# A change to a kernel

A Trainium2 kernel in raw Bass. Each change is traced through the code before it is run; then its result is given, and at the end why.

## The inputs

From the reference program:

~~~python
kernel_name = 'mk_metaformer_d2_conv_nchw256_r4_a02302'
~~~

The reference program's inputs, by name, type and shape:

~~~text
x: float32 [16, 64, 16, 16]
L0_conv_ca_w1: float32 [4, 64]
L0_conv_ca_b1: float32 [4]
L0_conv_ca_w2: float32 [64, 4]
L0_conv_ca_b2: float32 [64]
L0_conv_sa_w: float32 [1, 64, 3, 3]
L0_conv_sa_b: float32 [1]
L0_conv_tp_w1: float32 [4, 64]
L0_conv_tp_b1: float32 [4]
L0_conv_tp_w2: float32 [1, 4]
L0_conv_tp_b2: float32 [1]
L0_ffn_router_w: float32 [8, 64]
L0_ffn_w1: float32 [8, 64, 64]
L0_ffn_b1: float32 [8, 64]
L0_ffn_w2: float32 [8, 64, 64]
L0_ffn_b2: float32 [8, 64]
L1_conv_Wq: float32 [128, 64]
L1_conv_bq: float32 [128]
L1_conv_Wk: float32 [16, 64]
L1_conv_bk: float32 [16]
L1_conv_Wv: float32 [16, 64]
L1_conv_bv: float32 [16]
L1_conv_Wo: float32 [64, 128]
L1_conv_bo: float32 [64]
L1_ffn_Wr: float32 [64, 8]
L1_ffn_br: float32 [8]
L1_ffn_W1: float32 [8, 64, 64]
L1_ffn_b1: float32 [8, 64]
L1_ffn_g1: float32 [8, 64]
L1_ffn_be1: float32 [8, 64]
L1_ffn_m1: float32 [8, 64]
L1_ffn_v1: float32 [8, 64]
L1_ffn_W2: float32 [8, 64, 64]
L1_ffn_b2: float32 [8, 64]
L1_ffn_g2: float32 [8, 64]
L1_ffn_be2: float32 [8, 64]
L1_ffn_m2: float32 [8, 64]
L1_ffn_v2: float32 [8, 64]
L1_ffn_Wo: float32 [8, 64, 64]
L1_ffn_bo: float32 [8, 64]
~~~

## The kernel

This version passes the check below. Parts that the changes do not touch are left out, as marked.

~~~python
from contextlib import ExitStack
import numpy as np
import concourse.bass as bass
from concourse import mybir
F32 = mybir.dt.float32
F32R = mybir.dt.float32r
F16 = mybir.dt.float16
BF16 = mybir.dt.bfloat16
ALU = mybir.AluOpType
ACT = mybir.ActivationFunctionType
AX_X = mybir.AxisListType.X
P = 128
C = 64
B, H, W = 16, 16, 16
N = H * W
HALVES = 2
BH = B // HALVES
COLS = BH * N
Q = 512
NQ = COLS // Q
CR = 4
PARTS = 3
TAPS = 9
E = 8
PAIRS = E // 2
# ... lines 26 to 52 left out
STEPS = NQ * PAIRS
# ... lines 54 to 76 left out
def metaformer_kernel(nc, x_dram, weights_dram, out_dram):
    ctx = ExitStack()
    with ctx:
        def sb(name, shape, dt=F32):
            return ctx.enter_context(nc.sbuf_tensor(name, shape, dt))
        def sem(name):
            return ctx.enter_context(nc.semaphore(name))
        WT = sb("weights", [P, NCOL])
        def w(name, rows=slice(0, P), cols=None):
            a, b = AT[name]
            if cols is not None:
                a, b = a + cols.start, a + cols.stop
            return WT[rows, a:b]
        X = sb("x_resid", [P, COLS])
        HID = sb("hidden_of_all_tokens", [P, BH * COLS])
        QX, QT, SW, REL, AB, SQ, XC, RS = (HID[:, i * COLS:(i + 1) * COLS] for i in range(BH))
        T = sb("x_normed", [P, COLS])
# ... lines 94 to 96 left out
        U = sb("gated_x", [P, COLS])
# ... lines 98 to 129 left out
        both = sb("order_statistics", [P, 2])
# ... lines 131 to 140 left out
        ident16 = sb("ident_bf16", [P, P], BF16)
        B2 = sb("b2_parts", [P, PARTS, HALVES * C], BF16)
        b2_rest = sb("b2_rest", [P, HALVES * C])
        rows32 = sb("share_rows", [P, E * C + HALVES * C])
        TILES = B * N // P
        logits = sb("logits", [P, TILES, E])
        best = sb("best_logit", [P, TILES])
        second = sb("second_logit", [P, TILES])
        is_best = sb("is_best", [P, TILES, E])
        is_second = sb("is_second", [P, TILES, E])
        key = sb("tie_key", [P, TILES, E])
        key_max = sb("tie_key_max", [P, TILES])
        lead = sb("share_lead", [P, TILES])
        share1 = sb("best_share", [P, TILES])
        share2 = sb("second_share", [P, TILES])
        combine = sb("combine", [P, TILES, E])
        rest = sb("combine_rest", [P, TILES, E])
        combine3 = sb("combine_parts", [P, TILES, C], BF16)
        CT = sb("combine_rows", [P, COLS], BF16)
# ... lines 160 to 170 left out
        kmax = sb("key_max", [P, HALVES])
# ... lines 172 to 180 left out
        bq_parts = sb("bq_parts", [P, PARTS, P], BF16)
# ... lines 182 to 184 left out
        bn_c = sb("bn_shift", [P, 2 * PAIRS])
# ... lines 186 to 188 left out
        c2 = sb("bn_shift2", [P, E])
        neg_c2 = sb("bn_shift2_negated", [P, E])
        c2_rows = sb("bn_shift2_rows", [P, PAIRS, E])
# ... lines 192 to 196 left out
        fT = sb("f_weights_rows", [E, N])
        f_rest = sb("f_weights_rest", [P, 2, E])
        f_parts = sb("f_weights_parts", [P, 2, PARTS * E], BF16)
        fT3 = sb("f_weights_parts_rows", [PARTS * E, N], BF16)
        FW = SW.rearrange("p (e n) -> p e n", e=E)
        FB = REL[:, 0:N]
# ... lines 203 to 205 left out
        PS = ctx.enter_context(nc.psum_tensor("ps", [P, 8, Q], F32))
# ... lines 207 to 209 left out
        ln_taken, rs_ready, t_ready = sem("ln_taken"), sem("rs_ready"), sem("t_ready")
# ... lines 211 to 217 left out
        zeroed, taps_ready, taps_out, th_out, shifted_in = sem("zeroed"), sem("taps_ready"), sem("taps_out"), sem("th_out"), sem("shifted_in")
        rel_ready, rel_out, sw_ready, sw_out = sem("rel_ready"), sem("rel_out"), sem("sw_ready"), sem("sw_out")
        pooled_ready, ca_ready, ca1_out, cw_ready = (sem(n) for n in ("pooled_ready", "ca_ready", "ca1_out", "cw_ready"))
        u_ready, comp_ready = sem("u_ready"), sem("complement_ready")
        thr_ready, dve_counted, act_counted, counted = sem("thr_ready"), sem("dve_counted"), sem("act_counted"), sem("counted")
        chain_v, chain_g = sem("vector_chain"), sem("gpsimd_chain")
# ... lines 224 to 229 stand in the diff
        hs_ready, w2_done = sem("hs_ready"), sem("w2_done")
        y_taken, top_used = sem("y_taken"), sem("top_used")
        kb_in, bq_in, bq_zeroed, bq_split, bq_stacked = (sem(n) for n in ("kb_in", "bq_in", "bq_zeroed", "bq_split", "bq_stacked"))
        mask4_ready = sem("mask4_ready")
        k_ready, kmax_ready, kb_chain, ek_exp, ek_ready = (sem(n) for n in ("k_ready", "kmax_ready", "kb_chain", "ek_exp", "ek_ready"))
        krec_ready, v_ready, v_out, kt_ready, kt_out = (sem(n) for n in ("krec_ready", "v_ready", "v_out", "kt_ready", "kt_out"))
# ... lines 236 to 239 left out
        bn_chain, bn_rs, fl_ready, fl_chain, fe_ready, fw_ready = (sem(n) for n in ("bn_chain", "bn_rs", "fl_ready", "fl_chain", "fe_ready", "fw_ready"))
# ... lines 241 to 244 left out
        c2_ready, c2_out = sem("c2_ready"), sem("c2_out")
# ... lines 246 to 250 left out
        diff_ready, mask_ready, gated_ready, x1_ready = sem("diff_ready"), sem("mask_ready"), sem("gated_ready"), sem("x1_ready")
        out_done = sem("out_done")
        def cols(q, n=Q):
            return slice(q * n, (q + 1) * n)
# ... lines 255 to 258 left out
        class Chain:
# ... lines 260 to 264 left out
            def wait(self):
                self.eng.wait_ge(self.s, self.n)
# ... lines 267 to 273 left out
        def ln_pe_center(pe, n, q, x_wait):
            x_wait(q)
            pe.matmul(PS[:, center_bank(n, q)], w("center"), X[:, cols(q)], start=True, stop=True).then_inc(xc_ready, 1)
        def ln_pe_var(pe, n, q):
            pe.wait_ge(sq_ready, 4 * n + q + 1)
            if 4 * n + q >= 2:
                pe.wait_ge(ln_taken, 4 * n + q - (n < 3))
# ... lines 281 to 284 left out
        def ln_act_rstd(act, n, q, eps_col):
            act.wait_ge(var_ready, 4 * n + q + 1)
            if n:
                act.wait_ge(t_ready, 4 * n)
            act.activation(RS[:, cols(q)], PS[:, var_bank(n, q)], ACT.Ln, bias=w("eps", cols=slice(eps_col, eps_col + 1))).then_inc(ln_taken, 1)
            act.wait_ge(ln_taken, 4 * n + q + 1)
            act.activation(RS[:, cols(q)], RS[:, cols(q)], ACT.Exp, scale=-0.5).then_inc(rs_ready, 1)
        def ln_dve_copy(dve, n, q):
            dve.wait_ge(xc_ready, 4 * n + q + 1)
            if n:
                dve.wait_ge(t_ready, 4 * n)
            dve.tensor_copy(XC[:, cols(q)], PS[:, center_bank(n, q)]).then_inc(xc_copied, 1)
        def ln_dve_scale(dve, n, q, t_free=None):
# ... lines 298 to 301 left out
            dve.tensor_tensor(T[:, cols(q)], XC[:, cols(q)], RS[:, cols(q)], ALU.mult).then_inc(t_ready, 1)
# ... lines 303 to 310 left out
                ln_act_rstd(act, n, q, eps_col)
        def pair(name, p, n=P, rows=slice(0, P)):
            return w(name, rows, slice(p * n, (p + 1) * n))
        LO, HI = slice(0, C), slice(C, P)
        def keep_clock(pe, ap, bank, n):
            for _ in range(n):
# ... lines 317 to 329 stand in the diff
        def tile_of(i, banks):
            return PS[:, banks[i % len(banks)]]
        @block.sync
        def _(sp):
            x_v = x_dram.rearrange("(h b) c y x -> h c b (y x)", h=HALVES)
            sp.dma_start(WT[:, 0:FIRST], weights_dram[:, 0:FIRST]).then_inc(w_in, 16)
            for q in range(NQ):
                sp.dma_start(X[0:C, cols(q)].rearrange("c (b n) -> c b n", n=N), x_v[0, :, 2 * q:2 * q + 2]).then_inc(x_in[q], 16)
# ... lines 338 to 340 left out
            for own, other in ((LO, HI), (HI, LO)):
                sp.dma_start(wo_other[own, :], weights_dram[other, a:b]).then_inc(wo_in, 16)
            a = AT["kv_bias"][0]
            with nc.allow_non_contiguous_dma(reason="a column of biases"):
# ... lines 345 to 349 left out
            with nc.allow_non_contiguous_dma(reason="a column of biases turned into rows"):
                for h in range(HALVES):
                    for k in range(PARTS):
                        sp.dma_start(bq_rows[C * h + k:C * h + k + 1, :], weights_dram[:, a:a + 1].rearrange("p o -> o p")).then_inc(bq_in, 16)
            a, b = AT["sel"][0], AT["b2"][0]
            for h in range(HALVES):
                for k in range(PARTS):
# ... lines 357 to 360 left out
            for b in range(BH):
# ... lines 362 to 364 left out
                sp.dma_start(QT[g:g + HALVES * GROUP, :].rearrange("j (c n) -> j c n", c=C // GROUP), AB[:, b * N:(b + 1) * N]).then_inc(q_in, 16)
# ... lines 366 to 372 left out
            for h in range(HALVES):
                for k in range(PARTS):
# ... lines 375 to 377 left out
            for u in range(NQ):
                sp.wait_ge(x4_ready, 2 * u + 2)
                for h in range(HALVES):
                    sp.dma_start(o_v[h, :, 2 * u:2 * u + 2], X[h * C:(h + 1) * C, cols(u)].rearrange("c (b n) -> c b n", n=N)).then_inc(out_done, 16)
            sp.wait_ge(out_done, 16 * HALVES * NQ)
        @block.tensor
        def _(pe):
# ... lines 385 to 389 left out
            for q in range(NQ + 3):
# ... lines 391 to 396 left out
                if q >= 3:
                    pe.wait_ge(xc_copied, NQ)
                    pe.wait_ge(t_ready, q - 2)
                    pe.matmul(PS[0:40, 4 + q - 3], w("tap_th"), T[:, cols(q - 3)], start=True, stop=True).then_inc(taps_ready, 1)
# ... lines 401 to 454 left out
            pe.wait_ge(ln_taken, NQ)
# ... lines 456 to 495 left out
            for q in range(NQ + 1):
                if q < NQ:
                    pe.wait_ge(gated_ready, q + 1)
                    pe.matmul(PS[:, center_bank(1, q)], w("center"), U[:, cols(q)], start=False, stop=True, skip_group_check=True).then_inc(xc_ready, 1)
                if q >= 1:
                    ln_pe_var(pe, 1, q - 1)
            pe.wait_ge(late_in, 16)
# ... lines 503 to 511 stand in the diff
                if p == 0:
                    pe.wait_ge(t_ready, NQ + u + 1)
                if s >= 2:
                    pe.wait_ge(gelu_done, 2 * (s - 1))
                for h, rows in enumerate((LO, HI)):
                    z = tile_of(2 * s + h, Z_BANK)
# ... lines 518 to 570 stand in the diff
            for q in range(NQ + 1):
                if q < NQ:
                    ln_pe_center(pe, 2, q, lambda q: pe.wait_ge(y_taken, q + 1))
                if q >= 1:
                    ln_pe_var(pe, 2, q - 1)
            def queries(u):
# ... lines 577 to 580 left out
                for h, rows in enumerate((LO, HI)):
                    pe.matmul(PS[:, query_bank(2 * u + h)].rearrange("p (k c) -> p k c", c=P), ones16[rows, :], BQ[rows, :].unsqueeze(1).to_broadcast([C, 4, P]),
                              start=True, stop=False, skip_group_check=True)
                for k in range(4):
                    for h, rows in enumerate((LO, HI)):
                        last = pe.matmul(PS[:, query_bank(2 * u + h), cols(k, P)], T[rows, cols(4 * u + k, P)], w("wq", rows, cols(h, P)),
# ... lines 587 to 594 left out
            def attend(u):
# ... lines 596 to 598 left out
                for b in range(2):
                    for h in range(HALVES):
                        last = pe.matmul(PS[cols(h, C), 6 + u % 2, cols(b, N)], MB[:, h, 2 * u + b], QS[:, (2 * u + h) % 4, cols(b, N)], start=True, stop=True)
                last.then_inc(a_ready, 1)
            pe.wait_ge(bq_stacked, 16 * HALVES * PARTS)
            for q in range(NQ):
                pe.wait_ge(t_ready, 2 * NQ + q + 1)
# ... lines 606 to 609 left out
                for b in (2 * q, 2 * q + 1):
                    j = b % 4
                    last = pe.matmul(PS[32 * j:32 * j + 32, 6 + b // 4, 0:N], w("wkv", cols=slice(0, 32)), T[:, cols(b, N)], start=True, stop=True)
# ... lines 613 to 616 left out
            pe.wait_ge(ln_taken, 3 * NQ)
# ... lines 618 to 620 left out
            pe.wait_ge(c2_ready, 3)
# ... lines 622 to 702 left out
            def f_mid(s):
# ... lines 704 to 708 left out
                w2 = W2S[:, cols(p, C)]
# ... lines 710 to 773 left out
        def _(act):
# ... lines 775 to 787 left out
            act.wait_ge(zeroed, 1)
            for q in range(NQ):
                act.wait_ge(taps_ready, q + 1)
                act.activation(TH[32:40, cols(q)], PS[32:40, 4 + q], ACT.Relu, bias=w("tp_b1", slice(32, 40))).then_inc(th_out, 1)
                act.activation(padded_maps(PADDED[:, LEAD:LEAD + FLAT], q), maps(PS[0:18, 4 + q]), ACT.Copy).then_inc(taps_out, 1)
# ... lines 793 to 795 left out
            def channel_hidden(_):
                act.wait_ge(ca_ready, 1)
                act.activation(ca_h[:, :], PS[0:8, 3, 0:BH], ACT.Relu, bias=w("ca_b1", slice(0, 8)), scale=1.0 / N).then_inc(ca1_out, 1)
# ... lines 799 to 816 left out
            def full_below(n):
# ... lines 818 to 821 left out
                with nc.allow_low_precision(reason="whole numbers up to 2048"):
                    act.activation(SQ[:, 0:COLS - first], QT[:, first:COLS], ACT.Sigmoid, bias=at[:, n + 1:n + 2], scale=-1.0,
# ... lines 824 to 837 left out
            act.activation(SQ[:, :], QT[:, :], ACT.Sigmoid, bias=low[:, 0:1], scale=-1.0,
# ... lines 839 to 844 left out
            with act.If(act.value_load(fail_int[0:1, 0:1], min_val=0, max_val=P * P) > 0):
# ... lines 846 to 849 left out
                with nc.allow_low_precision(reason="whole numbers up to 2048"):
                    act.activation(SQ[:, :], QT[:, :], ACT.Sigmoid, bias=thr_top[:, 0:1], scale=-1.0,
                                   accum_out=counts[:, 1:2]).then_inc(top_counted, 1)
            for q in range(NQ):
                act.wait_ge(diff_ready, 2 * q + 2)
                act.activation(AB[:, cols(q)], AB[:, cols(q)], ACT.Sigmoid, scale=10.0 / SCALE).then_inc(mask_ready, 1)
# ... lines 856 to 860 left out
            act.activation(bn_a[:, :], bn_a[:, :], ACT.Exp, scale=-0.5).then_inc(bn_rs, 1)
            ln_act(act, 1, 1)
            act.preload_act_table(ACT.Gelu)
            def moe_gelu(s):
                p = s % PAIRS
# ... lines 866 to 885 stand in the diff
                act.wait_ge(q_ready, i // HALVES + 1)
                if i >= 4:
                    act.wait_ge(qt_ready, i - 3)
                act.activation(QB[:, i % 4], PS[:, query_bank(i)], ACT.Copy).then_inc(q_copied, 1)
            def queries_exp(i):
                act.wait_ge(qsub_ready, i + 1)
                act.activation(QB[:, i % 4], QB[:, i % 4], ACT.Exp).then_inc(qexp_ready, 1)
            def queries_store(i):
# ... lines 894 to 896 left out
                act.activation(QS[:, i % 4], PS[:, 4 + i % 2], ACT.Copy).then_inc(qs_ready, 1)
            def keys_exp(g):
                act.wait_ge(kb_chain, 2 * g + 2)
                act.activation(EK[:, cols(g, N)], PS[:, 6 + g, 0:N], ACT.Exp, bias=kbias[:, g:g + 1], accum_out=ksum[:, g:g + 1]).then_inc(ek_exp, 1)
            def keys_out(g):
                act.wait_ge(kt_ready, g + 1)
                act.activation(KT[:, cols(g, N)], PS[:, 6 + g, 0:N], ACT.Copy).then_inc(kt_out, 1)
            def mixes_out(h):
                act.wait_ge(mb_ready, h + 1)
                act.activation(MB[:, h], PS[:, 6 + h].rearrange("p (b c) -> p b c", b=BH), ACT.Copy).then_inc(mb_out, 1)
# ... lines 907 to 913 left out
            act.activation(V[:, :], PS[:, 3], ACT.Copy).then_inc(v_out, 1)
# ... lines 915 to 920 left out
            act.activation(CTX[:, :], PS[0:32, 2, 0:N], ACT.Identity, bias=vb[:, 0:1]).then_inc(cx_out, 1)
# ... lines 922 to 944 left out
            def f_h1(s):
# ... lines 946 to 951 left out
                for t in (2 * s, 2 * s + 1):
                    act.activation(h1_tile(t), tile_of(t, Z1_BANK), ACT.Relu, bias=bn_c[:, p:p + 1], scale=bn_a[:, p:p + 1]).then_inc(h1_ready, 1)
            act.wait_ge(bn_chain, 5)
# ... lines 955 to 959 left out
            for g in (1, 3):
                act.wait_ge(fb_ready, (2, 5)[g // 2])
                act.activation(FW[:, 2 * g:2 * g + 2], PS[:, Y2_BANK[1]].rearrange("p (g n) -> p g n", g=2), ACT.Copy).then_inc(fw_act, 1)
                if g == 1:
                    act.wait_ge(fb_ready, 3)
                    act.activation(FB[:, :], PS[:, Z2_BANK[2], 0:N], ACT.Copy).then_inc(fb_out, 1)
# ... lines 966 to 969 left out
        def _(dve):
# ... lines 971 to 1074 left out
            pick.wait()
            pick(dve.scalar_tensor_tensor(XC[:, :], QT[:, :], high[:, 0:1], QT[:, :], ALU.is_lt, ALU.mult))
            pick.wait()
            pick(dve.max(kept[:, :], XC[:, :]))
            pick.wait()
# ... lines 1080 to 1082 left out
            pick.wait()
            pick(dve.tensor_tensor(kept[:, :], kept[:, :], below[:, :], ALU.max))
            pick.wait()
            dve.tensor_tensor(spread[:, 0:GROUP * KEPT].rearrange("p (g k) -> p g k", k=KEPT), w("mask8").unsqueeze(2).to_broadcast([P, GROUP, KEPT]),
                              kept[:, :].unsqueeze(1).to_broadcast([P, GROUP, KEPT]), ALU.mult).then_inc(pick_ready, 1)
# ... lines 1088 to 1092 left out
            pick.wait()
            pick(dve.tensor_reduce(ranks[:, :], less, AX_X, ALU.add))
            pick.wait()
            for n in range(2):
                pick(dve.scalar_tensor_tensor(picked[:, n], ranks[:, :], aim[:, n:n + 1], kept[:, :], ALU.is_le, ALU.mult))
            pick.wait()
            pick(dve.reduce_max(picked1[:, :], picked[:, :, :], AX_X))
            pick.wait()
            dve.tensor_tensor(spread2[:, :, :], w("mask8").unsqueeze(1).to_broadcast([P, 2, GROUP]),
                              picked1[:, :].unsqueeze(2).to_broadcast([P, 2, GROUP]), ALU.mult).then_inc(pick_ready, 1)
            pick(dve.tensor_scalar(fail0[:, :], aim[:, 0:1], 0.0, None, ALU.is_lt))
            pick.wait()
            pick(dve.tensor_tensor(fail0[:, :], fail0[:, :], PS[:, 1, GROUP * KEPT + 1:GROUP * KEPT + 2], ALU.add))
            dve.wait_ge(pick_spread, 2)
            pick(dve.reduce_max(both[:, :], PS[:, 2, 0:2 * GROUP].rearrange("p (s j) -> p s j", s=2), AX_X))
            pick.wait()
            dve.scalar_tensor_tensor(fail[:, :], both[:, 1:2], TOP, fail0[:, :], ALU.is_ge, ALU.add).then_inc(pick_ready, 1)
            pick(dve.tensor_scalar(gt[:, :], both[:, 0:1], W_LOW, None, ALU.mult))
            pick.wait()
# ... lines 1112 to 1115 left out
            pick.wait()
            with dve.If(dve.value_load(fail_int[0:1, 0:1], min_val=0, max_val=P * P) > 0):
# ... lines 1118 to 1123 left out
                dve.tensor_tensor_reduce(out=XC[:, :], in0=XC[:, :], in1=QX[:, :], scale=1.0, scalar=0.0, op0=ALU.mult, op1=ALU.max,
# ... lines 1125 to 1128 left out
                dve.reduce_max(above[:, :], PS[:, 1, 0:8], AX_X).then_inc(chain_v, 1)
# ... lines 1130 to 1132 left out
                dve.tensor_scalar(flag[:, :], PS[:, 0, 1:2], C * N - RANK + 1.5, None, ALU.is_lt).then_inc(chain_v, 1)
                dve.wait_ge(chain_v, 6)
                dve.tensor_tensor(upper[:, :], upper[:, :], thr[:, :], ALU.subtract).then_inc(chain_v, 1)
# ... lines 1136 to 1148 left out
            for q in range(NQ + 1):
                if q < NQ:
                    for b in (2 * q, 2 * q + 1):
                        c = cols(b, N)
                        dve.scalar_tensor_tensor(AB[:, c], REL[:, c], neg_gt[:, b:b + 1], AB[:, c], ALU.mult, ALU.add).then_inc(diff_ready, 1)
                if q >= 1:
# ... lines 1155 to 1215 stand in the diff
            for s, rows in enumerate((LO, HI)):
                dve.tensor_tensor(W2S[rows, :].rearrange("p (g c) -> p g c", c=C), PS[rows, 6, 0:PAIRS * C].rearrange("p (g c) -> p g c", c=C),
                                  w("f_w2", rows).rearrange("p (g s c) -> p g s c", s=HALVES, c=C)[:, :, s], ALU.mult).then_inc(w2s_ready, 1)
            def keys_max(g):
                dve.wait_ge(k_ready, g + 1)
                dve.reduce_max(kmax[:, g:g + 1], PS[:, 6 + g, 0:N], AX_X).then_inc(kmax_ready, 1)
# ... lines 1222 to 1226 left out
            def keys_scale(g):
# ... lines 1228 to 1230 left out
                dve.tensor_scalar(EK[:, cols(g, N)], EK[:, cols(g, N)], krec[:, g:g + 1], None, ALU.mult).then_inc(ek_ready, 1)
            def by_head(ap):
                return ap.rearrange("p (g d) -> p g d", d=KD)
            def queries_max(i):
# ... lines 1235 to 1237 left out
                dve.reduce_max(qmax[:, i % 4], by_head(QB[:, i % 4]), AX_X).then_inc(qmax_ready, 1)
            def queries_sum(i):
                dve.wait_ge(qexp_ready, i + 1)
                dve.tensor_reduce(qsum[:, i % 2], by_head(QB[:, i % 4]), AX_X, ALU.add).then_inc(qsum_ready, 1)
# ... lines 1242 to 1245 left out
            def attn_add(u):
                dve.wait_ge(a_ready, u + 1)
                dve.scalar_tensor_tensor(X[:, cols(u)], PS[:, 6 + u % 2], w("bo"), X[:, cols(u)], ALU.add, ALU.add).then_inc(x3_ready, 1)
            for q in range(NQ + 2):
                if q < NQ:
                    ln_dve_copy(dve, 2, q)
                if q >= 2:
                    ln_dve_scale(dve, 2, q - 2, lambda _: dve.wait_ge(x_added, NQ))
# ... lines 1254 to 1308 left out
            def f_scale(s):
# ... lines 1310 to 1313 left out
                for t, e in ((2 * s, 2 * p), (2 * s + 1, 2 * p + 1)):
                    dve.scalar_tensor_tensor(HW[:, t % PAIRS].rearrange("p (b n) -> p b n", n=N), tile_of(t, Z2_BANK).rearrange("p (b n) -> p b n", n=N),
                                             neg_c2[:, e:e + 1], FW[:, e].unsqueeze(1).to_broadcast([P, 2, N]), ALU.max, ALU.mult).then_inc(hw_ready, 1)
            def f_add(u):
                dve.wait_ge(wo_done, PAIRS * (u + 1))
                dve.wait_ge(bias_added, 2 * u + 2)
                dve.tensor_tensor(X[:, cols(u)], PS[:, Y2_BANK[0]], X[:, cols(u)], ALU.add).then_inc(x4_ready, 1)
                dve.wait_ge(x4_ready, 2 * u + 1)
                dve.tensor_tensor(X[:, cols(u)], PS[:, Y2_BANK[1]], X[:, cols(u)], ALU.add).then_inc(x4_ready, 1)
# ... lines 1323 to 1326 left out
            f.wait()
            dve.tensor_copy(f_parts[:, :, E:2 * E], f_rest[:, :, :]).then_inc(part_ready, 1)
            dve.wait_ge(part_ready, 2)
            dve.tensor_tensor(f_parts[:, :, 2 * E:3 * E], f_rest[:, :, :], f_parts[:, :, E:2 * E], ALU.subtract).then_inc(part_ready, 1)
            dve.wait_ge(t3_ready, 1)
            dve.tensor_copy(fT3[:, :], PS[0:PARTS * E, 5].bitcast(BF16)[:, 0:N]).then_inc(t3_out, 1)
            dve.wait_ge(ft_ready, 1)
            dve.tensor_copy(fT[:, :], PS[0:E, Z2_BANK[2], 0:N]).then_inc(ft_out, 1)
# ... lines 1335 to 1345 left out
        def _(pool):
            pool.memset(PADDED[:, :], 0.0).then_inc(zeroed, 1)
# ... lines 1348 to 1350 left out
            pool.memset(combine3[:, :, :], 0.0).then_inc(zeroed, 1)
# ... lines 1352 to 1360 left out
            pool.wait_ge(parts_in, 16 * 2 * HALVES * PARTS)
            b2_rows = rows32[:, E * C:]
            pool.tensor_copy(ident16[:, :], w("ident"))
            pool.tensor_tensor(half_ident[:, :], w("ident", cols=LO), w("ident", cols=HI), ALU.add)
            pool.tensor_copy(SEL[:, :], rows32[:, 0:E * C])
            pool.tensor_copy(B2[:, 0], b2_rows).then_inc(parts_chain, 1)
            pool.wait_ge(parts_chain, 1)
            pool.tensor_tensor(b2_rest[:, :], b2_rows, B2[:, 0], ALU.subtract).then_inc(parts_chain, 1)
            pool.wait_ge(parts_chain, 2)
            pool.tensor_copy(B2[:, 1], b2_rest[:, :]).then_inc(parts_chain, 1)
            pool.wait_ge(parts_chain, 3)
            pool.tensor_tensor(B2[:, 2], b2_rest[:, :], B2[:, 1], ALU.subtract).then_inc(parts_ready, 1)
            pool.wait_ge(late_in, 16)
            pool.tensor_tensor(head_mask4[:, :], w("head_mask", cols=LO), w("head_mask", cols=HI), ALU.add).then_inc(mask4_ready, 1)
            pool.wait_ge(bq_in, 16 * HALVES * PARTS)
# ... lines 1376 to 1378 left out
            pool.tensor_tensor(bq_rest[:, :], bq_rows[:, :], bq_parts[:, 0], ALU.subtract).then_inc(bq_split, 1)
# ... lines 1380 to 1382 left out
            pool.tensor_tensor(bq_parts[:, 2], bq_rest[:, :], bq_parts[:, 1], ALU.subtract).then_inc(bq_split, 1)
            pool.wait_ge(cw_ready, 1)
            pool.wait_ge(t_ready, NQ)
            for q in range(NQ):
                pool.tensor_tensor(U[:, cols(q)].rearrange("p (b n) -> p b n", n=N), T[:, cols(q)].rearrange("p (b n) -> p b n", n=N),
                                   CW[:, 2 * q:2 * q + 2].unsqueeze(2).to_broadcast([P, 2, N]), ALU.mult).then_inc(chain_g, 1)
            for q in range(NQ):
                pool.wait_ge(chain_g, q + 1)
                pool.wait_ge(sw_out, q + 1)
# ... lines 1392 to 1403 stand in the diff
            pool.wait_ge(bn_chain, 2)
            pool.tensor_tensor(a2_diag[:, :, :], half_ident[:, :].unsqueeze(1).to_broadcast([P, PAIRS, C]),
                               bn_a[:, PAIRS:].unsqueeze(2).to_broadcast([P, PAIRS, C]), ALU.mult).then_inc(bn_chain, 1)
            pool.tensor_tensor(bn_c[:, :], bn_c[:, :], bn_a[:, :], ALU.mult).then_inc(bn_chain, 1)
            pool.wait_ge(bn_chain, 4)
# ... lines 1409 to 1414 stand in the diff
                ln_pool_square(pool, 2, q)
            def queries_sub(i):
                pool.wait_ge(qmax_ready, i + 1)
                q3 = QB[:, i % 4].rearrange("p (g d) -> p g d", d=KD)
                pool.tensor_tensor(q3, q3, qmax[:, i % 4].unsqueeze(2).to_broadcast([P, 32, KD]), ALU.subtract).then_inc(qsub_ready, 1)
            def queries_norm(i):
                pool.wait_ge(qrec_ready, i + 1)
                q3 = QB[:, i % 4].rearrange("p (g d) -> p g d", d=KD)
                pool.tensor_tensor(q3, q3, qrec[:, i % 4].unsqueeze(2).to_broadcast([P, 32, KD]), ALU.mult).then_inc(qn_ready, 1)
# ... lines 1424 to 1434 left out
            for b in range(BH):
                pool.tensor_tensor(X[:, cols(b, N)], X[:, cols(b, N)], FB[:, :], ALU.add).then_inc(bias_added, 1)
def pack_weights(v):
    a = np.zeros((P, NCOL), np.float32)
    def put(name, rows, value, cols=slice(None)):
        lo, hi = AT[name]
        a[rows, lo:hi][:, cols] = value
# ... lines 1442 to 1451 left out
    for h, rows in enumerate(half):
        put("center", rows, eye - 1 / C, slice(h * C, (h + 1) * C))
        put("mean", rows, 1 / C, slice(h * C, (h + 1) * C))
        put("tap_th", rows, v["L0_conv_sa_w"].reshape(C, TAPS), slice(h * TAPS, (h + 1) * TAPS))
        put("tap_th", rows, v["L0_conv_tp_w1"].T, slice(32 + h * CR, 32 + (h + 1) * CR))
        put("tp_b1", slice(32 + h * CR, 32 + (h + 1) * CR), v["L0_conv_tp_b1"][:, None])
        put("tp_w2", slice(32 + h * CR, 32 + (h + 1) * CR), v["L0_conv_tp_w2"].T, slice(h * C, (h + 1) * C))
        put("tap_sum", slice(h * TAPS, (h + 1) * TAPS), 1.0, slice(h * C, (h + 1) * C))
        put("ca_w1", rows, v["L0_conv_ca_w1"].T, slice(h * CR, (h + 1) * CR))
# ... lines 1461 to 1493 left out
    for e in range(E):
        rows = half[e % 2]
# ... lines 1496 to 1509 left out
~~~

## The check

Each version is built for the chip and then run in the instruction-level simulator with its race detector on. The run must end, and the outputs must be finite and agree with the reference within bounds. A version can fail by a data race, a semaphore race, a deadlock, NaN or inf, wrong values, a read of memory that it has not written, or a refusal by the build. The simulator fills memory that was never written with NaN and refuses most reads of bytes that still belong to an earlier tile.

## Change 1, to the kernel above

~~~diff
--- before.py
+++ after.py
@@ -224,6 +224,7 @@
         tail_ready, top_counted, tail_spread = sem("tail_ready"), sem("top_counted"), sem("tail_spread")
         gt_ready, gt_spread = sem("gt_ready"), sem("gt_spread")
         parts_chain, parts_ready = sem("parts_chain"), sem("parts_ready")
+        logits_copied = sem("logits_copied")
         logits_ready, lead_ready, tanh_ready, combine_ready = sem("logits_ready"), sem("lead_ready"), sem("tanh_ready"), sem("combine_ready")
         ct_ready, ct_out, x_added = sem("ct_ready"), sem("ct_out"), sem("x_added")
         z_ready, gelu_done, cb_ready = sem("z_ready"), sem("gelu_done"), sem("cb_ready")
@@ -317,13 +318,13 @@
                 pe.matmul(PS[:, bank, 0:N], ap[:, 0:P], ap[:, 0:N], start=True, stop=True)
         WARM = 6
         SW_BANK = (1, 0)
-        LOGIT_BANK = (0, 1)
-        TURN_BANK = (2, 0)
+        LOGIT_BANK = ((0, 1), (3, 2))
         Z_BANK = (4, 5, 6, 7)
-        CB_BANK = (2, 0, 1)
-        Y_BANK = 3
-        AHEAD = 10
-        SHARES_AT = 6
+        CB_BANK = (0, 1, 2)
+        Y_BANK = (3, 3, 4, 3)
+        AHEAD = 8
+        SHARES_AT = 3
+        TURNED = 8
         Z1_BANK = (0, 1, 2)
         Z2_BANK = (3, 6, 7)
         Y2_BANK = (4, 5)
@@ -503,9 +504,11 @@
             pe.wait_ge(sw_out, NQ)
             def route(q):
                 pe.wait_ge(t_ready, NQ + q + 1)
+                if q == 2:
+                    pe.wait_ge(ln_taken, 2 * NQ)
                 for j in range(4 * q, 4 * q + 4):
                     for h, rows in enumerate((LO, HI)):
-                        last = pe.matmul(PS[:, LOGIT_BANK[h], cols(j, E)], T[rows, cols(j, P)], w("router", rows), start=True, stop=True)
+                        last = pe.matmul(PS[:, LOGIT_BANK[q // 2][h], cols(j % 8, E)], T[rows, cols(j, P)], w("router", rows), start=True, stop=True)
                 last.then_inc(logits_ready, 1)
             def moe_up(s):
                 u, p = s // PAIRS, s % PAIRS
@@ -518,53 +521,75 @@
                     for e, out in ((2 * p, LO), (2 * p + 1, HI)):
                         last = pe.matmul(z[out], pair("w1", e, C, rows), T[rows, cols(u)], start=True, stop=True)
                 last.then_inc(z_ready, 1)
+            def share_bank(t):
+                return CB_BANK[(t + (t >= 2 * TURNED)) % 3]
             def moe_share(s):
                 u, p = s // PAIRS, s % PAIRS
-                if p == 0 and u % 2 == 0:
-                    pe.wait_ge(ct_out, u // 2 + 1)
+                if s in (0, TURNED):
+                    pe.wait_ge(ct_out, s // TURNED + 1)
+                if s == 0:
+                    pe.wait_ge(logits_copied, 2 * HALVES)
                 for h, rows in enumerate((LO, HI)):
-                    if 2 * s + h >= 3:
-                        pe.wait_ge(hs_ready, 2 * s + h - 2)
-                    cb = tile_of(2 * s + h, CB_BANK)
+                    t = 2 * s + h
+                    if t >= 3:
+                        pe.wait_ge(hs_ready, t - (1 if t in (2 * TURNED, 2 * TURNED + 1) else 2))
+                    cb = PS[:, share_bank(t)]
                     for e, out in enumerate((LO, HI)):
                         last = pe.matmul(cb[out], SEL[rows, cols(2 * p + e, C)], CT[rows, cols(u)], start=True, stop=True)
                     last.then_inc(cb_ready, 1)
+            def moe_turn(g):
+                pe.wait_ge(combine_ready, 3 * g + 3)
+                if g == 0:
+                    pe.wait_ge(parts_ready, 1)
+                    pe.wait_ge(ln_taken, 2 * NQ)
+                else:
+                    pe.wait_ge(hs_ready, 2 * TURNED - 2)
+                bank = (CB_BANK[0], CB_BANK[2 * TURNED % 3])[g]
+                for j in range(8):
+                    last = pe.transpose(PS[:, bank].bitcast(BF16)[:, cols(j, P)], combine3[:, 16 * g + 2 * j:16 * g + 2 * j + 2].rearrange("p t s -> p (t s)"), ident16[:, :])
+                last.then_inc(ct_ready, 1)
+            def moe_bias(u):
+                if u:
+                    pe.wait_ge(y_taken, (0, 1, 1, 2)[u])
+                if u == 2:
+                    pe.wait_ge(gelu_done, 2 * STEPS - 3)
+                for k in range(PARTS):
+                    for h, out in enumerate((LO, HI)):
+                        pe.matmul(PS[out, Y_BANK[u]], B2[:, k, cols(h, C)], CT[:, cols(u)], start=k == 0, stop=False)
             def moe_down(s):
                 u, p = s // PAIRS, s % PAIRS
                 if p == 0:
-                    if u:
-                        pe.wait_ge(y_taken, u)
-                    for k in range(PARTS):
-                        for h, out in enumerate((LO, HI)):
-                            pe.matmul(PS[out, Y_BANK], B2[:, k, cols(h, C)], CT[:, cols(u)], start=k == 0, stop=False)
+                    moe_bias(u)
                 pe.wait_ge(hs_ready, 2 * s + 2)
                 for h, out in enumerate((LO, HI)):
-                    last = pe.matmul(PS[out, Y_BANK], pair("w2", p, C), HID[:, cols(2 * s + h)], start=False, stop=p == PAIRS - 1)
+                    last = pe.matmul(PS[out, Y_BANK[u]], pair("w2", p, C), HID[:, cols(2 * s + h)], start=False, stop=p == PAIRS - 1)
                 if p == PAIRS - 1:
                     last.then_inc(w2_done, 1)
             route(0)
+            route(1)
             pe.wait_ge(xc_copied, 2 * NQ)
             moe_up(0)
             moe_up(1)
-            for q in range(1, NQ):
-                route(q)
-            for s in range(2, AHEAD):
+            moe_up(2)
+            route(2)
+            moe_up(3)
+            route(3)
+            moe_up(4)
+            moe_up(5)
+            moe_turn(0)
+            for s in range(6, AHEAD):
                 moe_up(s)
-            pe.wait_ge(parts_ready, 1)
-            pe.wait_ge(combine_ready, 3)
-            pe.wait_ge(ln_taken, 2 * NQ)
-            for g in range(2):
-                for j in range(8):
-                    last = pe.transpose(PS[:, TURN_BANK[g]].bitcast(BF16)[:, cols(j, P)], combine3[:, 16 * g + 2 * j:16 * g + 2 * j + 2].rearrange("p t s -> p (t s)"), ident16[:, :])
-                last.then_inc(ct_ready, 1)
-            pe.wait_ge(ct_out, 2)
             moe_share(0)
             for s in range(STEPS):
                 if s + AHEAD < STEPS:
                     moe_up(s + AHEAD)
-                if s + 1 < STEPS:
+                if s + 1 < STEPS and s + 1 != TURNED:
                     moe_share(s + 1)
                 moe_down(s)
+                if s == TURNED - 2:
+                    moe_turn(1)
+                if s + 1 == TURNED:
+                    moe_share(s + 1)
             pe.wait_ge(gelu_done, 2 * STEPS)
             pe.wait_ge(diag_ready, 1)
             pe.matmul(PS[:, 6, 0:PAIRS * C], w("mean"), a2_diag[:, :, :].rearrange("p g c -> p (g c)"), start=True, stop=True).then_inc(a2_ready, 1)
@@ -866,20 +891,22 @@
                 act.wait_ge(z_ready, s + 1)
                 for t in (2 * s, 2 * s + 1):
                     act.activation(HID[:, cols(t)], tile_of(t, Z_BANK), ACT.Gelu, bias=w("b1", cols=slice(p, p + 1))).then_inc(gelu_done, 1)
-            for s in range(SHARES_AT):
+            def shares_tanh(g):
+                act.wait_ge(lead_ready, g + 1)
+                act.activation(lead[:, cols(g, TILES // 2)], lead[:, cols(g, TILES // 2)], ACT.Tanh, scale=0.5).then_inc(tanh_ready, 1)
+            for s in range(STEPS):
                 moe_gelu(s)
-            act.wait_ge(lead_ready, 1)
-            act.activation(lead[:, :], lead[:, :], ACT.Tanh, scale=0.5).then_inc(tanh_ready, 1)
-            for s in range(SHARES_AT, STEPS):
-                moe_gelu(s)
-                if s == SHARES_AT + 2:
-                    act.wait_ge(bn_chain, 5)
-                    act.wait_ge(zeroed, 3)
-                    for own in (LO, HI):
-                        for k, of in enumerate((LO, HI)):
-                            act.activation(c2[own, k::HALVES], bn_c[of, PAIRS:], ACT.Copy).then_inc(c2_out, 1)
-                    for k, own in enumerate((LO, HI)):
-                        act.activation(c2_rows[own].rearrange("p g e -> p (g e)")[:, k::E + HALVES], bn_c[own, PAIRS:], ACT.Copy).then_inc(c2_ready, 1)
+                if s == SHARES_AT - 1:
+                    shares_tanh(0)
+                if s == AHEAD + 4:
+                    shares_tanh(1)
+            act.wait_ge(bn_chain, 5)
+            act.wait_ge(zeroed, 3)
+            for own in (LO, HI):
+                for k, of in enumerate((LO, HI)):
+                    act.activation(c2[own, k::HALVES], bn_c[of, PAIRS:], ACT.Copy).then_inc(c2_out, 1)
+            for k, own in enumerate((LO, HI)):
+                act.activation(c2_rows[own].rearrange("p g e -> p (g e)")[:, k::E + HALVES], bn_c[own, PAIRS:], ACT.Copy).then_inc(c2_ready, 1)
             act.preload_act_table_set("natural_log_exp_and_others")
             ln_act(act, 2, 0)
             def queries_out(i):
@@ -1155,61 +1182,110 @@
                     dve.wait_ge(mask_ready, q)
                     dve.tensor_tensor(U[:, cols(q - 1)], U[:, cols(q - 1)], AB[:, cols(q - 1)], ALU.mult).then_inc(gated_ready, 1)
             ln_dve(dve, 1)
-            dve.wait_ge(logits_ready, NQ)
             top = pick
-            def by_token(ap, n=E):
-                return ap[:, :].unsqueeze(2).to_broadcast([P, TILES, n])
-            rank = w("expert_rank").unsqueeze(1).to_broadcast([P, TILES, E])
-            for h in range(HALVES):
-                top(dve.tensor_copy(logits[:, h::HALVES, :], PS[:, LOGIT_BANK[h], 0:TILES // HALVES * E].rearrange("p (j e) -> p j e", e=E)))
-            for n, (m, chosen) in enumerate(((best, is_best), (second, is_second))):
+            T16 = TILES // 2
+            def by_token(ap, g, n=E):
+                return ap[:, cols(g, T16)].unsqueeze(2).to_broadcast([P, T16, n])
+            def of(ap, g):
+                return ap[:, cols(g, T16)]
+            rank = w("expert_rank").unsqueeze(1).to_broadcast([P, T16, E])
+            def logits_out(g):
+                dve.wait_ge(logits_ready, 2 * g + 2)
+                for h in range(HALVES):
+                    dve.tensor_copy(logits[:, T16 * g + h:T16 * (g + 1):HALVES, :],
+                                    PS[:, LOGIT_BANK[g][h], 0:T16 // HALVES * E].rearrange("p (j e) -> p j e", e=E)).then_inc(logits_copied, 1)
+            def route_max(g, m):
+                if m is best:
+                    dve.wait_ge(logits_copied, HALVES * (g + 1))
                 top.wait()
-                top(dve.reduce_max(m[:, :], logits[:, :, :], AX_X))
+                top(dve.reduce_max(of(m, g), of(logits, g), AX_X))
                 top.wait()
-                top(dve.tensor_tensor(key[:, :, :], logits[:, :, :], by_token(m), ALU.is_equal))
+                top(dve.tensor_tensor(of(key, g), of(logits, g), by_token(m, g), ALU.is_equal))
+            def route_key(g):
                 top.wait()
-                top(dve.tensor_tensor(key[:, :, :], key[:, :, :], rank, ALU.mult))
+                top(dve.tensor_tensor(of(key, g), of(key, g), rank, ALU.mult))
                 top.wait()
-                top(dve.reduce_max(key_max[:, :], key[:, :, :], AX_X))
+                top(dve.reduce_max(of(key_max, g), of(key, g), AX_X))
+            def route_choose(g, chosen):
                 top.wait()
-                top(dve.tensor_tensor(chosen[:, :, :], by_token(key_max), rank, ALU.is_equal))
+                top(dve.tensor_tensor(of(chosen, g), by_token(key_max, g), rank, ALU.is_equal))
+                if chosen is is_best:
+                    top.wait()
+                    top(dve.scalar_tensor_tensor(of(logits, g), of(chosen, g), -1e30, of(logits, g), ALU.mult, ALU.add))
+            def route_lead(g):
                 top.wait()
-                if n == 0:
-                    top(dve.scalar_tensor_tensor(logits[:, :, :], chosen[:, :, :], -1e30, logits[:, :, :], ALU.mult, ALU.add))
-            dve.tensor_tensor(lead[:, :], best[:, :], second[:, :], ALU.subtract).then_inc(lead_ready, 1)
-            dve.wait_ge(tanh_ready, 1)
-            top(dve.tensor_scalar(share1[:, :], lead[:, :], 0.5, 0.5, ALU.mult, ALU.add))
-            top(dve.tensor_scalar(share2[:, :], lead[:, :], -0.5, 0.5, ALU.mult, ALU.add))
-            top.wait()
-            top(dve.tensor_tensor(combine[:, :, :], is_best[:, :, :], by_token(share1), ALU.mult))
-            top.wait()
-            top(dve.tensor_tensor(is_second[:, :, :], is_second[:, :, :], by_token(share2), ALU.mult))
-            top.wait()
-            top(dve.tensor_tensor(combine[:, :, :], combine[:, :, :], is_second[:, :, :], ALU.add))
-            top.wait()
-            dve.wait_ge(zeroed, 2)
-            dve.tensor_copy(combine3[:, :, 0:E], combine[:, :, :]).then_inc(combine_ready, 1)
-            dve.wait_ge(combine_ready, 1)
-            top(dve.tensor_tensor(rest[:, :, :], combine[:, :, :], combine3[:, :, 0:E], ALU.subtract))
-            top.wait()
-            dve.tensor_copy(combine3[:, :, E:2 * E], rest[:, :, :]).then_inc(combine_ready, 1)
-            dve.wait_ge(combine_ready, 2)
-            dve.tensor_tensor(combine3[:, :, 2 * E:3 * E], rest[:, :, :], combine3[:, :, E:2 * E], ALU.subtract).then_inc(combine_ready, 1)
-            for g in range(2):
+                dve.tensor_tensor(of(lead, g), of(best, g), of(second, g), ALU.subtract).then_inc(lead_ready, 1)
+            def route_shares(g):
+                dve.wait_ge(tanh_ready, g + 1)
+                top(dve.tensor_scalar(of(share1, g), of(lead, g), 0.5, 0.5, ALU.mult, ALU.add))
+                top(dve.tensor_scalar(of(share2, g), of(lead, g), -0.5, 0.5, ALU.mult, ALU.add))
+                top.wait()
+            def route_combine(g):
+                top(dve.tensor_tensor(of(combine, g), of(is_best, g), by_token(share1, g), ALU.mult))
+                top(dve.tensor_tensor(of(is_second, g), of(is_second, g), by_token(share2, g), ALU.mult))
+                top.wait()
+                top(dve.tensor_tensor(of(combine, g), of(combine, g), of(is_second, g), ALU.add))
+                top.wait()
+            def route_parts(g):
+                dve.wait_ge(zeroed, 2)
+                c3 = of(combine3, g)
+                dve.tensor_copy(c3[:, :, 0:E], of(combine, g)).then_inc(combine_ready, 1)
+                dve.wait_ge(combine_ready, 3 * g + 1)
+                top(dve.tensor_tensor(of(rest, g), of(combine, g), c3[:, :, 0:E], ALU.subtract))
+                top.wait()
+                dve.tensor_copy(c3[:, :, E:2 * E], of(rest, g)).then_inc(combine_ready, 1)
+                dve.wait_ge(combine_ready, 3 * g + 2)
+                dve.tensor_tensor(c3[:, :, 2 * E:3 * E], of(rest, g), c3[:, :, E:2 * E], ALU.subtract).then_inc(combine_ready, 1)
+            def shares_out(g):
                 dve.wait_ge(ct_ready, g + 1)
-                dve.tensor_copy(CT[:, cols(g, 1024)], PS[:, TURN_BANK[g]].bitcast(BF16)).then_inc(ct_out, 1)
+                bank = (CB_BANK[0], CB_BANK[2 * TURNED % 3])[g]
+                dve.tensor_copy(CT[:, cols(g, 1024)], PS[:, bank].bitcast(BF16)).then_inc(ct_out, 1)
+            logits_out(0)
+            route_max(0, best)
+            route_key(0)
+            route_choose(0, is_best)
+            route_max(0, second)
+            route_key(0)
+            route_choose(0, is_second)
+            route_lead(0)
+            route_shares(0)
+            route_combine(0)
+            route_parts(0)
+            logits_out(1)
+            route_max(1, best)
+            shares_out(0)
             def moe_scale(s):
                 for t in (2 * s, 2 * s + 1):
                     dve.wait_ge(gelu_done, t + 1)
                     dve.wait_ge(cb_ready, t + 1)
-                    dve.tensor_tensor(HID[:, cols(t)], HID[:, cols(t)], tile_of(t, CB_BANK), ALU.mult).then_inc(hs_ready, 1)
+                    cb = PS[:, CB_BANK[(t + (t >= 2 * TURNED)) % 3]]
+                    dve.tensor_tensor(HID[:, cols(t)], HID[:, cols(t)], cb, ALU.mult).then_inc(hs_ready, 1)
             def moe_add(u):
                 dve.wait_ge(w2_done, u + 1)
-                dve.tensor_tensor(X[:, cols(u)], PS[:, Y_BANK], X[:, cols(u)], ALU.add).then_inc(y_taken, 1)
-            dve.wait_ge(x_added, NQ)
-            for s in range(STEPS):
+                dve.wait_ge(x_added, u + 1)
+                dve.tensor_tensor(X[:, cols(u)], PS[:, Y_BANK[u]], X[:, cols(u)], ALU.add).then_inc(y_taken, 1)
+            moe_scale(0)
+            route_key(1)
+            moe_scale(1)
+            route_choose(1, is_best)
+            moe_scale(2)
+            route_max(1, second)
+            moe_scale(3)
+            route_key(1)
+            route_choose(1, is_second)
+            route_lead(1)
+            moe_scale(4)
+            moe_add(0)
+            route_shares(1)
+            moe_scale(5)
+            route_combine(1)
+            moe_scale(6)
+            route_parts(1)
+            moe_scale(7)
+            shares_out(1)
+            for s in range(TURNED, STEPS):
                 moe_scale(s)
-                if s and s % PAIRS == 0:
+                if s % PAIRS == 0:
                     moe_add(s // PAIRS - 1)
             moe_add(NQ - 1)
             dve.wait_ge(a2_ready, 1)
@@ -1392,12 +1468,6 @@
                 pool.tensor_tensor(U[:, cols(q)], U[:, cols(q)], SW[:, cols(q)], ALU.mult).then_inc(u_ready, 1)
             for q in range(NQ):
                 ln_pool_square(pool, 1, q)
-            for q in range(NQ):
-                pool.tensor_tensor(X[:, cols(q)], X[:, cols(q)], U[:, cols(q)], ALU.add).then_inc(x1_ready, 1)
-            for q in range(NQ):
-                pool.wait_ge(t_ready, NQ + q + 1)
-                pool.wait_ge(x1_ready, q + 1)
-                pool.tensor_tensor(X[:, cols(q)], X[:, cols(q)], T[:, cols(q)], ALU.add).then_inc(x_added, 1)
             pool.wait_ge(bn_rs, 2)
             pool.tensor_tensor(bn_a[:, :], bn_a[:, :], w("bn_g"), ALU.mult).then_inc(bn_chain, 1)
             pool.tensor_tensor(bn_c[:, :], w("bn_b"), w("bn_m"), ALU.subtract).then_inc(bn_chain, 1)
@@ -1409,6 +1479,14 @@
             pool.tensor_tensor(bn_c[:, :], bn_c[:, :], w("bn_be"), ALU.add).then_inc(bn_chain, 1)
             pool.tensor_scalar(a2_diag[:, :, :], a2_diag[:, :, :], float(C), 0.0, ALU.mult, ALU.add).then_inc(diag_ready, 1)
             pool.memset(c2_rows[:, :, :], 0.0).then_inc(zeroed, 1)
+            pool.wait_ge(t_ready, 2 * NQ)
+            for u in range(NQ):
+                pool.wait_ge(hs_ready, 2 * PAIRS * u + 1)
+                for b in (2 * u, 2 * u + 1):
+                    pool.tensor_tensor(X[:, cols(b, N)], X[:, cols(b, N)], U[:, cols(b, N)], ALU.add).then_inc(x1_ready, 1)
+                    pool.wait_ge(x1_ready, b + 1)
+                    last = pool.tensor_tensor(X[:, cols(b, N)], X[:, cols(b, N)], T[:, cols(b, N)], ALU.add)
+                last.then_inc(x_added, 1)
             pool.wait_ge(c2_out, 4)
             pool.tensor_scalar(neg_c2[:, :], c2[:, :], -1.0, 0.0, ALU.mult, ALU.add).then_inc(c2_ready, 1)
             for q in range(NQ):
~~~

### Trace

1. The hunks, in order:
   - Semaphore `logits_copied` is added.
   - Constants: `LOGIT_BANK = ((0, 1), (3, 2))`, `CB_BANK = (0, 1, 2)`, `Y_BANK = (3, 3, 4, 3)`, `AHEAD = 8`, `SHARES_AT = 3`, `TURNED = 8`; `TURN_BANK` goes.
   - PE `route`: logits in two groups, columns `j % 8`, a wait on `ln_taken` for q == 2.
   - PE MoE: `share_bank`, `moe_turn(g)`, `moe_bias(u)`, a new issue order over banks 0-7, `CT`, `combine3`.
   - ACT: `shares_tanh(g)` after steps 2 and 12; the `c2` copies move behind all gelus.
   - DVE: routing split into halves g and woven with `moe_scale`; `moe_add` waits on `x_added`.
   - Pool: the X additions move behind the `bn` work, run per image, and wait on `hs_ready`.

2. Logit indices. `route(q)` writes bank `LOGIT_BANK[q // 2][h]`, columns `cols(j % 8, 8)`. For q=0,1, j=0..7 fills 64 columns of banks 0 and 1. For q=2,3, j=8..15 fills 64 columns of banks 3 and 2. `logits_out(g)` reads `0:T16 // HALVES * E` = 0:64 into `logits[:, 16g+h:16(g+1):2]`, eight tiles 16g+2k+h. That is the old tile number 2j+h. Shapes [P,8,8] match on both sides.

3. Are banks 0-3 free for the logits? Banks 0 and 1 follow `pe.wait_ge(sw_out, NQ)` as before. Banks 3 and 2 come after `pe.wait_ge(ln_taken, 2 * NQ)`, which stands for every variance tile of norm 1. `var_bank` is not printed, but every norm-1 variance read has finished at that count. PE's own earlier writes are in order.

4. Prologue deadlock check. PE: route 0, 1, up 0, 1, 2, route 2, up 3, route 3, up 4, 5, turn 0, up 6, 7, share 0.
   - up 2 needs `gelu_done` 2, up 3 needs 4, up 4 needs 6; ACT supplies six before it stops at `shares_tanh(0)`.
   - `shares_tanh(0)` needs `lead_ready` 1. DVE needs `logits_ready` 2 (route 0 and 1) and nothing later.
   - up 5 needs `gelu_done` 8, gelu step 3, after the tanh. up 3 is issued already.
   - turn 0 needs `combine_ready` 3, which DVE reaches before `logits_out(1)`.
   - `logits_out(1)` needs `logits_ready` 4 (route 3), issued before turn 0.
   - share 0 needs `ct_out` 1 and `logits_copied` 4, both from DVE before `moe_scale(0)`.
   
   No cycle.

5. Bank 0 reuse by turn 0: the last reader is `logits_out(0)`. `route_max(0, best)` waits `logits_copied` 2, and the parts come at the end of that chain, so `combine_ready` 3 follows it. Bank 3 for `moe_bias(0)` and bank 2 for t=2 hold group-1 logits; share 0 has already waited for `logits_copied` 4.

6. Rotation of the share banks. t=0,1,2,3 use 0,1,2,0; t=13,14,15 use 1,2,0. From t=16 the index is t+1: t=16 → 2, 17 → 0, 18 → 1, 19 → 2, 20 → 0.
   - t=3 waits `hs_ready` 1: t=0 read.
   - t=16 waits 15: t=14 read. t=17 waits 16: t=15 read.
   - t=18 is on bank 1, last used by turn 1; share 8 waits `ct_out` 2.
   - t=19 waits 17: t=16 read. t=31 waits 29: its bank 2 was read by t=28.
   
   Turn 1 uses `CB_BANK[16 % 3]` = 1, last used by t=13, and waits 2*8-2 = 14. `shares_out` computes the same bank, and DVE's `cb` the same shift.

7. Middle trips. At s=3 PE issues up 11, share 4, down 3 (`w2_done` 1). At s=4: up 12 (`gelu_done` 22), share 5 (`hs_ready` 8 and 9), then `moe_bias(1)` waiting `y_taken` 1. DVE after `moe_scale(3)` finishes `route_lead(1)`, scales step 4, runs `moe_add(0)` (needs `w2_done` 1, `x_added` 1), then waits `tanh_ready` 2. ACT does `shares_tanh(1)` after gelu 12, whose `z_ready` 13 comes from up 12, ahead of any wait on the shares. `lead_ready` 2 is there. Closed.

8. Second half. DVE: scale 5, combine, scale 6, parts, scale 7, `shares_out(1)`. PE: share 7 and down 6 (`hs_ready` 14) precede turn 1 (`combine_ready` 6). Scale 7 needs `cb_ready` 16, issued by share 7 before turn 1. down 7 needs 16; share 8 then needs `ct_out` 2. All are supplied. `CT` columns 1024 on are written while PE reads only 0 to 1023 (u = 0, 1), so no overlap.

9. Bank 4 for Y of u=2. Last Z tile on bank 4 is t=28; `moe_bias(2)` waits `gelu_done` 2*16-3 = 29, so ACT has read it. up 15 was issued at s=7, on banks 6 and 7. u=3 goes back to bank 3 and waits `y_taken` 2, the end of `moe_add(1)`. u=1 waits 1.

10. Does norm 2 overwrite bank 4 too early? `ln_pe_center(pe, 2, 0, …)` waits only `y_taken` 1, and `center_bank` is not printed; bank 4 is possible. `moe_add(2)` reads bank 4 in DVE order after scale 12 and before scale 13. PE has waited `hs_ready` 32 in down 15. VectorE's queue is strict FIFO, by the Trainium skill's PSUM page. The VectorE page warns that a same-engine read-after-write is not made safe by the drain; here the matter is a read completed before a later instruction's semaphore, so the warning does not bite. Ordered behind `moe_add(2)`, even if it is bank 4.

11. DVE hazards. Each dependent pair has `top.wait()` or its own semaphore: `key` then times rank, `key_max`, `chosen`, the -1e30 update, `lead`. `route_combine` issues two independent products after the wait ending `route_shares`. `route_parts(1)` waits `combine_ready` 4 and 5, which only its own copies supply. `combine3` slices have E columns at 0, 8, 16 and zeros by `zeroed` 2. Operands are SBUF, or a single PSUM input.

12. Pool additions. `pool.wait_ge(hs_ready, 2 * PAIRS * u + 1)` gives 1, 9, 17, 25: scales 0, 4, 8, 12. `moe_add(0)` follows scale 4, `moe_add(1)` scale 8, `moe_add(2)` scale 12, `moe_add(3)` scale 15; each needed `x_added` is reachable. `x1_ready` waits b+1 separate the two updates of each image.

13. Only the odd image's second add increments `x_added`. Does it cover the even image's? Each Q7 core takes its share of the next instruction only after finishing the current one, per the skill's GPSIMD page, and completion needs all eight cores; its warning concerns partitions of another core, while here each partition stays with its own core. Covered.

14. Lifetimes of the operands. `T` is next overwritten by `ln_dve_scale(dve, 2, …)`, behind `x_added` NQ. `U` has final values before `t_ready` 8. PE's norm-1 reads of X precede: Pool's squares for norm 1 come first. Whether an unprinted line reuses `U` within this window cannot be seen; DVE's later norm is behind the adds. HID: gelu 2 and 3 now may write `QT` before route 3, yet `QT` readers precede `t_ready` 5 on DVE.

15. Moved `c2` copies: `bn_chain` 5 and `zeroed` 3 come from Pool before its X loop; Pool's `c2_out` 4 wait is after the loop, and all gelus precede without needing it. No cycle. `Tanh` twice between gelus changes at most table loads.

16. No fault found. The riskiest new access is Y of u=2 in bank 4: its entry is closed by `pe.wait_ge(gelu_done, 2 * STEPS - 3)`, its exit by `pe.wait_ge(hs_ready, 2 * s + 2)` at s=15. The forecast is a pass; the unprinted uses of `U` and the old constants remain the doubt.

Verdict before the run: it passes the check (chance of passing: 83 in 100).

### Result

The version passed the check. It also gave the right result on a Trainium2 chip.

## Why change 1 passed

A near version failed with a data race:

~~~text
PsumBankConflict: PSUM bank conflict (core 0): PE WRITE(ps) and the earlier DVE READ(ps) both use PSUM bank 0, partitions 0-31, and nothing orders them: the earlier instruction is DVE instruction #88 and engine PE is only synchronized with DVE instructions through #86.
Prior Instruction I-1831 : DVE TensorCopy wait:S[logits_ready]>=2 out=[dt.float32@logits_set:[[256, 128], [16, 8], [1, 8]]] in=[dt.float32@ps_set:[[4096, 128], [1, 64]]]  update:S[logits_copied]++1
[cut]
~~~

From that version to this one:

~~~diff
--- before.py
+++ after.py
@@ -319,7 +319,7 @@
         WARM = 6
         SW_BANK = (1, 0)
-        LOGIT_BANK = (0, 1)
+        LOGIT_BANK = ((0, 1), (3, 2))
         Z_BANK = (4, 5, 6, 7)
-        CB_BANK = (2, 0, 1)
+        CB_BANK = (0, 1, 2)
         Y_BANK = (3, 3, 4, 3)
         AHEAD = 8
@@ -505,7 +505,9 @@
             def route(q):
                 pe.wait_ge(t_ready, NQ + q + 1)
+                if q == 2:
+                    pe.wait_ge(ln_taken, 2 * NQ)
                 for j in range(4 * q, 4 * q + 4):
                     for h, rows in enumerate((LO, HI)):
-                        last = pe.matmul(PS[:, LOGIT_BANK[h], cols(j, E)], T[rows, cols(j, P)], w("router", rows), start=True, stop=True)
+                        last = pe.matmul(PS[:, LOGIT_BANK[q // 2][h], cols(j % 8, E)], T[rows, cols(j, P)], w("router", rows), start=True, stop=True)
                 last.then_inc(logits_ready, 1)
             def moe_up(s):
@@ -1192,5 +1194,5 @@
                 for h in range(HALVES):
                     dve.tensor_copy(logits[:, T16 * g + h:T16 * (g + 1):HALVES, :],
-                                    PS[:, LOGIT_BANK[h], cols(g, T16 // HALVES * E)].rearrange("p (j e) -> p j e", e=E)).then_inc(logits_copied, 1)
+                                    PS[:, LOGIT_BANK[g][h], 0:T16 // HALVES * E].rearrange("p (j e) -> p j e", e=E)).then_inc(logits_copied, 1)
             def route_max(g, m):
                 if m is best:
~~~

The easiest place to break was the logits banks. DVE drains group 0 with `logits_out(0)` after `logits_ready` 2, while PE goes on to `route(2)`, which in the near version has behind it only `t_ready` and such earlier waits as `moe_up(2)`'s `gelu_done` 2; no wait there covers that drain. In the near version `LOGIT_BANK = (0, 1)` served all four q, so `route(2)` could write other columns of bank 0 while DVE still read columns 0 to 63. The message shows it: a DVE TensorCopy with `logits_ready>=2` reading `[1, 64]`, against a PE write in bank 0, partitions 0-31, with nothing ordering them. The PE instruction has no id there; `route(2)` is the likely one. The rule is in the message and the PSUM page: a bank and quadrant collide whatever the columns.

Here `LOGIT_BANK = ((0, 1), (3, 2))` sends q=2,3 to banks 3 and 2, and `logits_out(1)` reads `LOGIT_BANK[g][h]`. The new `pe.wait_ge(ln_taken, 2 * NQ)` holds that write until norm 1's variance tiles are read. Bank 0 is next written by `moe_turn(0)`, behind `combine_ready` 3, which follows `route_max(0, best)`'s wait for `logits_copied` 2. Banks 1, 2 and 3 are next written behind `pe.wait_ge(logits_copied, 2 * HALVES)`.

The trace in hindsight. The forecast was right. Steps 3 and 5 decided it: separate banks for the second group, then `combine_ready` 3 and `logits_copied` 4 before reuse. Step 2 checked the columns but never said why one pair of banks would collide.
Step 14 is right that gelu 2 and 3 may now write `QT` before route 3: `QT` is HID columns `COLS` to `2 * COLS`, tiles 4 to 7, and up 2 and up 3 are now issued before route 3, where the old order issued only up 0 and up 1 before it.
Steps 3, 10 and 14 leaned on left-out lines (`var_bank`, `center_bank`, uses of `U`). The pass settles those doubts for the simulator, and the chip run gave the right result.

To carry over. When a producer's output is split into groups so that a reader can drain one while the next is written, check that the groups lie in different PSUM banks or that a wait covers the drain; disjoint columns of one bank are not enough.
